# A change to a kernel

A Trainium2 kernel in Tile for eight cores. Each change is traced through the code before it is run; then its result is given, and at the end why.

## The reference

~~~python
import numpy as np
import jax
import jax.numpy as jnp
def _softmax(x, axis=-1):
    return jax.nn.softmax(x, axis=axis)
def _gelu(x):
    return jax.nn.gelu(x, approximate=True)
def _silu(x):
    return jax.nn.silu(x)
def _sigmoid(x):
    return jax.nn.sigmoid(x)
def _layernorm(x, axis=-1, eps=1e-05):
    m = jnp.mean(x, axis=axis, keepdims=True)
    v = jnp.var(x, axis=axis, keepdims=True)
    return (x - m) / jnp.sqrt(v + eps)
def _scatter_add(tgt, idx, src, axis=0):
    return tgt.at[idx].add(src)
def _segment_sum(src, seg, n):
    return jax.ops.segment_sum(src, seg, n)
kernel_name = 'mk_seq_postln_d1_jaxref_r4_0c1eed'
def setup_float32(seed: int=0):
    np.random.seed(seed)
    _w = jnp.asarray
    def _L0_attn_setup():
        import jax, jax.numpy as jnp
        import numpy as np
        B, T, D = (8, 1024, 256)
        LN_EPS = 1e-05
        def _diagonal_ssm_layer(x, Wd, bd, Wi, bi, gamma, beta):
            decays = jax.nn.sigmoid(jnp.einsum('btd,de->bte', x, Wd) + bd)
            inj = jnp.einsum('btd,de->bte', x, Wi) + bi
            def step(h, di):
                d, i = di
                h = d * h + i
                return (h, h)
            h0 = jnp.zeros((x.shape[0], x.shape[2]), dtype=x.dtype)
            _, states = jax.lax.scan(step, h0, (decays.transpose(1, 0, 2), inj.transpose(1, 0, 2)))
            states = states.transpose(1, 0, 2)
            mean = jnp.mean(states, axis=-1, keepdims=True)
            var = jnp.var(states, axis=-1, keepdims=True)
            normed = (states - mean) * jax.lax.rsqrt(var + LN_EPS) * gamma + beta
            return normed + x
        key = jax.random.key(0)
        k0, k1, k2 = jax.random.split(key, 3)
        scale = 0.02
        x = jax.random.normal(k0, (B, T, D), dtype=jnp.float32)
        Wd = jax.random.normal(k1, (D, D), dtype=jnp.float32) * scale
        bd = jnp.full((D,), 1.4, dtype=jnp.float32)
        Wi = jax.random.normal(k2, (D, D), dtype=jnp.float32) * scale
        bi = jnp.zeros((D,), dtype=jnp.float32)
        gamma = jnp.ones((D,), dtype=jnp.float32)
        beta = jnp.zeros((D,), dtype=jnp.float32)
        return {'x': x, 'Wd': Wd, 'bd': bd, 'Wi': Wi, 'bi': bi, 'gamma': gamma, 'beta': beta}
    _L0_attn_in = _L0_attn_setup()
    def _L0_ffn_setup():
        import jax, jax.numpy as jnp
        import numpy as np
        E, K = (8, 4)
        B, S, D = (4, 256, 256)
        H = D * 2 * 4 // 3
        def _swiglu(u, w1, w2, w3):
            h = jnp.einsum('...d,hd->...h', u, w1)
            v = jnp.einsum('...d,hd->...h', u, w2)
            return jnp.einsum('...h,dh->...d', jax.nn.sigmoid(h) * h * v, w3)
        key = jax.random.key(0)
        ks = jax.random.split(key, 9)
        std = 0.02
        return {'x': jax.random.normal(ks[0], (B, S, D), jnp.float32), 'Wg': jax.random.normal(ks[1], (E, D), jnp.float32) * std, 'routing_bias': jnp.zeros((E,), jnp.float32), 'W1': jax.random.normal(ks[2], (E, H, D), jnp.float32) * std, 'W2': jax.random.normal(ks[3], (E, H, D), jnp.float32) * std, 'W3': jax.random.normal(ks[4], (E, D, H), jnp.float32) * std, 'Ws1': jax.random.normal(ks[5], (H, D), jnp.float32) * std, 'Ws2': jax.random.normal(ks[6], (H, D), jnp.float32) * std, 'Ws3': jax.random.normal(ks[7], (D, H), jnp.float32) * std}
    _L0_ffn_in = _L0_ffn_setup()
    _d = {'L0_attn_x': _L0_attn_in['x'], 'L0_attn_Wd': _L0_attn_in['Wd'], 'L0_attn_bd': _L0_attn_in['bd'], 'L0_attn_Wi': _L0_attn_in['Wi'], 'L0_attn_bi': _L0_attn_in['bi'], 'L0_attn_gamma': _L0_attn_in['gamma'], 'L0_attn_beta': _L0_attn_in['beta'], 'L0_ffn_Wg': _L0_ffn_in['Wg'], 'L0_ffn_routing_bias': _L0_ffn_in['routing_bias'], 'L0_ffn_W1': _L0_ffn_in['W1'], 'L0_ffn_W2': _L0_ffn_in['W2'], 'L0_ffn_W3': _L0_ffn_in['W3'], 'L0_ffn_Ws1': _L0_ffn_in['Ws1'], 'L0_ffn_Ws2': _L0_ffn_in['Ws2'], 'L0_ffn_Ws3': _L0_ffn_in['Ws3']}
    _x0 = _d['L0_attn_x']
    _d['L0_attn_x'] = jax.random.normal(jax.random.fold_in(jax.random.key(0), 1), (2, 2048, 256), dtype=_x0.dtype)
    del _x0
    return _d
def reference_float32(L0_attn_x, L0_attn_Wd, L0_attn_bd, L0_attn_Wi, L0_attn_bi, L0_attn_gamma, L0_attn_beta, L0_ffn_Wg, L0_ffn_routing_bias, L0_ffn_W1, L0_ffn_W2, L0_ffn_W3, L0_ffn_Ws1, L0_ffn_Ws2, L0_ffn_Ws3):
    def _L0_attn_ref(x, Wd, bd, Wi, bi, gamma, beta):
        import jax, jax.numpy as jnp
        import numpy as np
        B, T, D = (8, 1024, 256)
        LN_EPS = 1e-05
        def _diagonal_ssm_layer(x, Wd, bd, Wi, bi, gamma, beta):
            decays = jax.nn.sigmoid(jnp.einsum('btd,de->bte', x, Wd) + bd)
            inj = jnp.einsum('btd,de->bte', x, Wi) + bi
            def step(h, di):
                d, i = di
                h = d * h + i
                return (h, h)
            h0 = jnp.zeros((x.shape[0], x.shape[2]), dtype=x.dtype)
            _, states = jax.lax.scan(step, h0, (decays.transpose(1, 0, 2), inj.transpose(1, 0, 2)))
            states = states.transpose(1, 0, 2)
            mean = jnp.mean(states, axis=-1, keepdims=True)
            var = jnp.var(states, axis=-1, keepdims=True)
            normed = (states - mean) * jax.lax.rsqrt(var + LN_EPS) * gamma + beta
            return normed + x
        return _diagonal_ssm_layer(x, Wd, bd, Wi, bi, gamma, beta)
    def _L0_ffn_ref(x, Wg, routing_bias, W1, W2, W3, Ws1, Ws2, Ws3):
        import jax, jax.numpy as jnp
        import numpy as np
        E, K = (8, 4)
        B, S, D = (4, 256, 256)
        H = D * 2 * 4 // 3
        def _swiglu(u, w1, w2, w3):
            h = jnp.einsum('...d,hd->...h', u, w1)
            v = jnp.einsum('...d,hd->...h', u, w2)
            return jnp.einsum('...h,dh->...d', jax.nn.sigmoid(h) * h * v, w3)
        gate = jnp.einsum('bsd,ed->bse', x, Wg) + routing_bias
        _, top_idx = jax.lax.top_k(gate, K)
        mask = jax.nn.one_hot(top_idx, E, dtype=gate.dtype).sum(-2)
        masked_gate = jnp.where(mask > 0, gate, -jnp.inf)
        probs = jax.nn.softmax(masked_gate, axis=-1)
        weights = probs * mask
        out = _swiglu(x, Ws1, Ws2, Ws3)
        h1 = jnp.einsum('bsd,ehd->ebsh', x, W1)
        h2 = jnp.einsum('bsd,ehd->ebsh', x, W2)
        eo = jnp.einsum('ebsh,edh->ebsd', jax.nn.sigmoid(h1) * h1 * h2, W3)
        out = out + jnp.einsum('ebsd,bse->bsd', eo, weights)
        return out
    x = L0_attn_x
    x = _layernorm(x + _L0_attn_ref(x, L0_attn_Wd, L0_attn_bd, L0_attn_Wi, L0_attn_bi, L0_attn_gamma, L0_attn_beta), axis=-1)
    x = _layernorm(x + _L0_ffn_ref(x, L0_ffn_Wg, L0_ffn_routing_bias, L0_ffn_W1, L0_ffn_W2, L0_ffn_W3, L0_ffn_Ws1, L0_ffn_Ws2, L0_ffn_Ws3), axis=-1)
    return x
_drawn_inputs = setup_float32
def setup_float32(seed=0):
    import zlib
    import numpy as np
    out = dict(_drawn_inputs(seed))
    spreads = {'L0_attn_bd': (1.399999976158142, 0.2),
     'L0_attn_bi': (0.0, 0.1),
     'L0_attn_gamma': (1.0, 0.2),
     'L0_attn_beta': (0.0, 0.1),
     'L0_ffn_routing_bias': (0.0, 0.8)}
    factors = {'L0_ffn_Wg': 5.618,
     'L0_ffn_W1': 4.065,
     'L0_ffn_W2': 3.999,
     'L0_ffn_W3': 4.004,
     'L0_ffn_Ws1': 3.615,
     'L0_ffn_Ws2': 3.563,
     'L0_ffn_Ws3': 3.561}
    for name, (base, spread) in spreads.items():
        noise = np.random.default_rng([zlib.crc32(name.encode()), seed]).standard_normal(out[name].shape)
        drawn = base * np.exp(spread * noise) if base else spread * noise
        out[name] = jnp.asarray(drawn.astype(out[name].dtype))
    for name, factor in factors.items():
        out[name] = (out[name] * factor).astype(out[name].dtype)
    return out
def setup_inputs():
    return {k: jnp.asarray(v).astype(jnp.bfloat16) for k, v in setup_float32(0).items()}
def reference(**inputs):
    out = reference_float32(**{k: v.astype(jnp.float32) for k, v in inputs.items()})
    return jax.tree.map(lambda v: v.astype(jnp.bfloat16), out)
~~~

## The kernel

This version passes the check below.

~~~python
import numpy as np
import concourse.bass as bass
from concourse import mybir
BF = mybir.dt.bfloat16
F32 = mybir.dt.float32
ALU = mybir.AluOpType
ACT = mybir.ActivationFunctionType
X = mybir.AxisListType.X
H = 682
D = 256
REM = H - 640
EPS = 1e-5
C8 = ("core_a", "core_b", "hbm")
GROUPS = [list(range(8))]
def input_shard_spec():
    return {
        "L0_attn_x": ("core_a", ("core_b", "hbm"), None),
        "L0_ffn_W1": (C8, None, None),
        "L0_ffn_W2": (C8, None, None),
        "L0_ffn_W3": (C8, None, None),
    }
SHARED = 8
def _tables():
    import ml_dtypes
    sel = np.zeros((128, 3, 128), dtype=ml_dtypes.bfloat16)
    for t in range(3):
        for i in range(3):
            sel[t * 3 + i, t, 42 * i : 42 * i + 42] = 1
    mask = np.zeros((8, 8), dtype=np.float32)
    for p in range(8):
        for r in range(8):
            mask[p, r] = float(r // 4 == p // 4 and r < p)
    return sel, mask
def kernel(tc, ins, outs):
    from contextlib import ExitStack
    with ExitStack() as st:
        eng = mybir.EngineType
        st.enter_context(tc.manual_schedule(engines={eng.PE, eng.Activation, eng.DVE, eng.Pool, eng.SP}))
        _body(tc, ins, outs, st)
def _body(tc, ins, outs, st):
    nc = tc.nc
    x = ins["L0_attn_x"]
    out = outs[0]
    sel_np, mask_np = _tables()
    sel_d = nc.inline_tensor(sel_np, name="k_sel")
    mask_d = nc.inline_tensor(mask_np, name="k_mask")
    sb = st.enter_context(tc.sbuf_pool(name="sb", bufs=1))
    wk = st.enter_context(tc.sbuf_pool(name="wk", bufs=4))
    ps = st.enter_context(tc.psum_pool(name="ps", bufs=4))
    pm_ = st.enter_context(tc.psum_pool(name="pm", bufs=2))
    py = st.enter_context(tc.psum_pool(name="py", bufs=2))
    ident = sb.tile([128, 128], BF, name="ident")
    sel = sb.tile([128, 3, 128], BF, name="sel")
    wT = sb.tile([128, 4, 128], BF, name="wT")
    mask = sb.tile([128, 8], F32, name="mask")
    xrow = sb.tile([128, 4, D], BF, name="xrow")
    wd = sb.tile([128, 2, D], BF, name="wd")
    wi = sb.tile([128, 2, D], BF, name="wi")
    bd = sb.tile([128, 2], BF, name="bd")
    bi = sb.tile([128, D], BF, name="bi")
    rb = sb.tile([128, 8], BF, name="rb")
    gam = sb.tile([128, D], BF, name="gam")
    bet = sb.tile([128, D], BF, name="bet")
    wgn = sb.tile([8, D], BF, name="wgn")
    wgT = sb.tile([128, 2, 8], BF, name="wgT")
    w1s = sb.tile([128, 6, D], BF, name="w1s")
    w2s = sb.tile([128, 6, D], BF, name="w2s")
    w3s = sb.tile([128, 2, H], BF, name="w3s")
    w1o = sb.tile([128, 6, D], BF, name="w1o")
    w2o = sb.tile([128, 6, D], BF, name="w2o")
    w3o = sb.tile([128, 2, H], BF, name="w3o")
    stage = sb.tile([128, 5, 768], BF, name="stage")
    stage_s = sb.tile([128, 5, 768], BF, name="stage_s")
    stage_r = sb.tile([128, 6, REM], BF, name="stage_r")
    recv = [sb.tile([128, 8, 768], BF, name=f"recv{c}") for c in range(5)]
    recv_r = sb.tile([128, 9, 6, REM], BF, name="recv_r")
    wrem = sb.tile([128, 6, 384], BF, name="wrem")
    warm = sb.tile([128, 512], BF, name="warm")
    cs = sb.tile([128, 4], F32, name="cs")
    crecv = sb.tile([128, 8, 4], F32, name="crecv")
    w3rem = sb.tile([126, 3, D], BF, name="w3rem")
    orow = sb.tile([128, 4, D], BF, name="orow")
    obuf = [sb.tile([128, 8, D], BF, name=f"obuf{i}") for i in range(4)]
    zero = sb.tile([128, 512], F32, name="zero")
    def load(q, dst, src):
        q.dma_start(out=dst, in_=src)
    def rows(a):
        return a[0:640, :].rearrange("(t p) d -> p t d", p=128)
    def bcast(a):
        return a.unsqueeze(0).to_broadcast([128, D])
    own = [ins["L0_ffn_W1"][0], ins["L0_ffn_W2"][0], ins["L0_ffn_W3"][0]]
    shr = [ins["L0_ffn_Ws1"][:, :], ins["L0_ffn_Ws2"][:, :], ins["L0_ffn_Ws3"][:, :]]
    nc.vector.memset(bi[:], 0.0)
    nc.vector.memset(warm[:], 1.0)
    xv = x[0].rearrange("(t p) d -> p t d", p=128)
    load(nc.scalar, bi[0:1, :], ins["L0_attn_bi"][:].unsqueeze(0))
    load(nc.sync, xrow[:], xv)
    nc.scalar.preload_act_table(ACT.Sigmoid)
    load(nc.sync, wd[:], ins["L0_attn_Wd"][:].rearrange("(k p) e -> p k e", p=128))
    load(nc.sync, wi[:], ins["L0_attn_Wi"][:].rearrange("(k p) e -> p k e", p=128))
    load(nc.scalar, bd[:], ins["L0_attn_bd"][:].rearrange("(k p) -> p k", p=128))
    load(nc.scalar, bet[:], bcast(ins["L0_attn_beta"][:]))
    load(nc.sync, w1o[:, 0:5, :], rows(own[0]))
    load(nc.sync, w2o[:, 0:5, :], rows(own[1]))
    load(nc.sync, w3o[:], own[2].rearrange("(k p) h -> p k h", p=128))
    load(nc.scalar, wgn[:], ins["L0_ffn_Wg"][:, :])
    load(nc.scalar, gam[:], bcast(ins["L0_attn_gamma"][:]))
    load(nc.scalar, rb[:], ins["L0_ffn_routing_bias"][:].unsqueeze(0).to_broadcast([128, 8]))
    pid = nc.sync.partition_id()
    load(nc.sync, mask[:], mask_d[bass.ds(pid, 1), :].to_broadcast([128, 8]))
    load(nc.sync, w1s[:, 0:5, :], rows(shr[0]))
    load(nc.sync, w2s[:, 0:5, :], rows(shr[1]))
    def late_loads():
        load(nc.sync, w3s[:], shr[2].rearrange("(k p) h -> p k h", p=128))
        for w, a in ((w1o, own[0]), (w2o, own[1]), (w1s, shr[0]), (w2s, shr[1])):
            load(nc.sync, w[0:REM, 5, :], a[640:H, :])
        load(nc.sync, sel[:], sel_d[:, :, :])
    nc.gpsimd.memset(ident[:], 1.0)
    nc.gpsimd.affine_select(
        ident[:], ident[:], pattern=[[-1, 128]], compare_op=ALU.is_equal, fill=0.0, base=0, channel_multiplier=1
    )
    nc.gpsimd.memset(zero[:], 0.0)
    nc.gpsimd.memset(wrem[:, :, 378:384], 0.0)
    nc.gpsimd.memset(wT[:], 0.0)
    nhalf = sb.tile([128, 1], F32, name="nhalf")
    nc.vector.memset(nhalf[:], -0.5)
    cc = st.enter_context(
        tc.collective(
            replica_groups=GROUPS,
            shared_outs=[
                crecv[:],
                *[r[:] for r in recv],
                recv_r[:, 0:8],
                *[o[:] for o in obuf],
            ],
            sems=15,
        )
    )
    s_carry, s_w, s_r, s_o = cc.sems[0], cc.sems[1:6], cc.sems[6:8], cc.sems[8:15]
    def warm_up(n):
        pw = pm_.tile([128, 512], F32, name="pwarm", tag="m")
        for _ in range(n):
            nc.tensor.matmul(pw[:], warm[:, 0:128], warm[:], start=True, stop=True)
    warm_up(4)
    xT = sb.tile([128, 2, 512], BF, name="xT")
    pd = [py.tile([128, 512], F32, name="pd", tag="y") for _ in range(2)]
    pi = [ps.tile([128, 512], F32, name="pi", tag="h") for _ in range(2)]
    xpt = [ps.tile([128, 512], BF, name="pt", tag="h") for _ in range(2)]
    bdf = sb.tile([128, 2], F32, name="bdf")
    dec = sb.tile([128, 2, 512], F32, name="dec")
    hl = sb.tile([128, 2, 512], BF, name="hl")
    pp = sb.tile([128, 2, 512], BF, name="pp")
    def bias(m):
        nc.tensor.matmul(pi[m][:], bi[:, m * 128 : (m + 1) * 128], warm[:], start=False, stop=True)
    for k in range(2):
        for t in range(4):
            nc.tensor.transpose(xpt[k][:, t * 128 : (t + 1) * 128], xrow[:, t, k * 128 : (k + 1) * 128], ident[:])
        nc.vector.tensor_copy(xT[:, k, :], xpt[k][:])
    nc.vector.tensor_copy(bdf[:], bd[:])
    for m in range(2):
        for w, p in ((wd, pd[m]), (wi, pi[m])):
            for k in range(2):
                nc.tensor.matmul(
                    p[:], w[:, k, m * 128 : (m + 1) * 128], xT[:, k, :], start=(k == 0), stop=(w is wd and k == 1)
                )
        bias(m)
        nc.scalar.activation(dec[:, m, :], pd[m][:], ACT.Sigmoid, bias=bdf[:, m : m + 1])
        nc.vector.tensor_tensor_scan(hl[:, m, :], dec[:, m, :], pi[m][:], 0.0, ALU.mult, ALU.add)
    xb = sb.tile([128, 4, D], F32, name="xb")
    def make_xb(t0):
        v = xb[:, t0 : t0 + 2, :]
        nc.gpsimd.tensor_scalar(v, xrow[:, t0 : t0 + 2, :], 2.0, None, ALU.mult)
        nc.gpsimd.tensor_tensor(v, v, bet[:].unsqueeze(1).to_broadcast([128, 2, D]), ALU.add)
    make_xb(0)
    dec2 = sb.tile([128, 2, 256], F32, name="dec2")
    for m in range(2):
        nc.gpsimd.tensor_tensor(dec2[:, m, :], dec[:, m, 0:256], dec[:, m, 256:512], ALU.mult)
    def transpose_rem(w1, w2, w3, dst):
        pt = pm_.tile([128, 4, REM], BF, name="pwr", tag="m")
        for i, w in enumerate((w1, w2)):
            for k in range(2):
                nc.tensor.transpose(
                    pt[:, 2 * i + k, :], w[0:REM, 5, k * 128 : (k + 1) * 128], ident[0:REM, 0:REM]
                )
        nc.scalar.copy(dst[:, 0:4, :], pt[:])
        nc.scalar.copy(dst[:, 4:6, :], w3[:, :, 640:H])
    def transpose_w12(c, w1, w2, pt):
        for i, w in enumerate((w1, w2)):
            for k in range(2):
                nc.tensor.transpose(
                    pt[:, (2 * i + k) * 128 : (2 * i + k + 1) * 128], w[:, c, k * 128 : (k + 1) * 128], ident[:]
                )
    def transpose_w3(c, w3, pt):
        for k in range(2):
            nc.tensor.transpose(pt[:, k * 128 : (k + 1) * 128], w3[:, k, c * 128 : (c + 1) * 128], ident[:])
    def transpose_own(c):
        pt = pm_.tile([128, 768], BF, name="pw", tag="m")
        transpose_w12(c, w1o, w2o, pt)
        transpose_w3(c, w3o, pt[:, 512:768])
        nc.scalar.copy(stage[:, c, :], pt[:])
    def transpose_shared(c):
        pt = pm_.tile([128, 512], BF, name="pws", tag="m")
        transpose_w12(c, w1s, w2s, pt)
        nc.scalar.copy(stage_s[:, c, 0:512], pt[:])
    def transpose_shared_w3(c0, c1, copy):
        pt = ps.tile([128, c1 - c0, 256], BF, name="pws3", tag="h")
        for c in range(c0, c1):
            transpose_w3(c, w3s, pt[:, c - c0, :])
        copy(stage_s[:, c0:c1, 512:768], pt[:])
    nc.vector.tensor_copy(cs[:, 2:4], hl[:, :, 511])
    nc.vector.tensor_reduce(cs[:, 0:2], dec2[:], X, ALU.mult)
    inc = cc.remote_dma_broadcast_einops(
        crecv[:], cs[:], remote_sem=s_carry, repeat="R p f -> S p R f"
    )
    cc.wait_inc(s_carry, inc, acquire=[crecv[:]])
    junk = sb.tile([1, 4], F32, name="junk")
    load(nc.sync, junk[:], cs[0:1, :])
    late_loads()
    for m in range(2):
        nc.vector.tensor_tensor_scan(pp[:, m, :], dec[:, m, :], zero[:], 1.0, ALU.mult, ALU.add)
    def send_chunk(c):
        inc = cc.remote_dma_broadcast_einops(recv[c][:], stage[:, c, :], remote_sem=s_w[c], repeat="R p f -> S p R f")
        cc.wait_inc(s_w[c], inc, acquire=[recv[c][:]])
    for c in range(5):
        transpose_own(c)
        if c < 4:
            send_chunk(c)
        if c == 0:
            make_xb(2)
    def send_rem():
        inc = cc.remote_dma_broadcast_einops(
            recv_r[:, 0:8].rearrange("p r j f -> p r (j f)"),
            stage_r[:].rearrange("p j f -> p (j f)"),
            remote_sem=s_r[0],
            repeat="R p f -> S p R f",
        )
        cc.wait_inc(s_r[0], inc, acquire=[recv_r[:, 0:8]])
    pst = [py.tile([128, 2, D], F32, name="pst", tag="y") for _ in range(2)]
    def states(t, src, rhs, first, last):
        for m in range(2):
            nc.tensor.matmul(
                pst[t // 2][:, t % 2, m * 128 : (m + 1) * 128],
                src[:, m, t * 128 : (t + 1) * 128],
                rhs[m],
                start=(first and t % 2 == 0 and m == 0),
                stop=last,
                skip_group_check=True,
            )
    for t in range(4):
        states(t, hl, [ident[:], ident[:]], True, False)
    pg = pm_.tile([128, 2, 8], BF, name="pg", tag="m")
    for k in range(2):
        nc.tensor.transpose(pg[:, k, :], wgn[:, k * 128 : (k + 1) * 128], ident[0:8, 0:8])
    nc.scalar.copy(wgT[:], pg[:])
    nc.scalar.preload_act_table(ACT.Abs_reciprocal_sqrt)
    transpose_shared(0)
    pmk = sb.tile([128, 8, 2], F32, name="pmk")
    hm = sb.tile([128, 8, 2], F32, name="hm")
    mb = mask[:].unsqueeze(2).to_broadcast([128, 8, 2])
    nc.vector.scalar_tensor_tensor(pmk[:], crecv[:, :, 0:2], 1.0, mb, ALU.subtract, ALU.mult)
    nc.vector.tensor_tensor(hm[:], crecv[:, :, 2:4], mb, ALU.mult)
    nc.vector.tensor_scalar(pmk[:], pmk[:], 1.0, None, ALU.add)
    car = sb.tile([128, 2, 8], F32, name="car")
    for m in range(2):
        nc.vector.tensor_tensor_scan(car[:, m, :], pmk[:, :, m], hm[:, :, m], 0.0, ALU.mult, ALU.add)
    dcar = [sb.tile([128, 128], BF, name=f"dcar{m}") for m in range(2)]
    for m in range(2):
        nc.vector.tensor_scalar(dcar[m][:], ident[:], car[:, m, 7:8], None, ALU.mult)
    for t in range(4):
        states(t, pp, [dcar[0][:], dcar[1][:]], False, True)
    def make_wrem():
        nc.gpsimd.tensor_copy(
            wrem[:, :, 0:378].rearrange("p j (e f) -> p j e f", e=9), recv_r[:].rearrange("p e j f -> p j e f")
        )
    x1 = [sb.tile([128, D], BF, name=f"x1_{t}") for t in range(4)]
    x1T = [sb.tile([128, 2, 128], BF, name=f"x1T{t}") for t in range(4)]
    S = [dict() for _ in range(4)]
    def stats(src):
        stt = wk.tile([128, 6], F32, name="stt")
        mv = wk.tile([128, 2], F32, name="mv", bufs=8)
        nc.vector.bn_stats(stt[:], src)
        nc.vector.bn_aggr(mv[:], stt[:])
        return mv
    def rstd(mv, eng):
        rs = wk.tile([128, 1], F32, name="rs", bufs=8)
        eng.tensor_scalar(rs[:], mv[:, 1:2], EPS, None, ALU.add)
        nc.gpsimd.tensor_tensor(rs[:], rs[:], nhalf[:], ALU.pow)
        return rs
    eps_t = sb.tile([128, 1], F32, name="eps_t")
    nc.gpsimd.memset(eps_t[:], EPS)
    def rstd_act(mv):
        rs = wk.tile([128, 1], F32, name="rs", bufs=8)
        nc.scalar.activation(rs[:], mv[:, 1:2], ACT.Abs_reciprocal_sqrt, bias=eps_t[:])
        return rs
    def neg_mean(mv, rs, eng):
        nm = wk.tile([128, 1], F32, name="nm", bufs=8)
        eng.tensor_scalar(nm[:], mv[:, 0:1], -1.0, None, ALU.mult)
        eng.tensor_tensor(nm[:], nm[:], rs[:], ALU.mult)
        return nm
    def pst_of(t):
        return pst[t // 2][:, t % 2, :]
    def stats_a(key, t, src):
        stt = wk.tile([128, 6], F32, name="stt")
        nc.vector.bn_stats(stt[:], src)
        S[t][key] = stt
    def stats_b(key, t):
        mv = wk.tile([128, 2], F32, name="mv", bufs=8)
        nc.vector.bn_aggr(mv[:], S[t][key][:])
        S[t][key] = mv
    def stats_c(key, t, eng=nc.vector):
        mv = S[t][key]
        S[t][key] = mv, (rstd_act(mv) if eng == "act" else rstd(mv, eng))
    def lnBa(t):
        stats_a("st1", t, pst_of(t))
    def lnBb(t):
        stats_b("st1", t)
    def lnBc(t, eng=nc.vector):
        stats_c("st1", t, eng)
    def lnEa(t):
        stats_a("st2", t, S[t]["r1"][:])
    def lnEb(t):
        stats_b("st2", t)
    def lnEc(t, eng=nc.vector):
        stats_c("st2", t, eng)
    def lnC(t):
        t1 = wk.tile([128, D], F32, name="t1")
        nc.vector.scalar_tensor_tensor(t1[:], pst_of(t), S[t]["st1"][0][:, 0:1], gam[:], ALU.subtract, ALU.mult)
        S[t]["t1"] = t1
    def lnD(t):
        r1 = wk.tile([128, D], F32, name="r1")
        nc.vector.scalar_tensor_tensor(r1[:], S[t]["t1"][:], S[t]["st1"][1][:], xb[:, t, :], ALU.mult, ALU.add)
        S[t]["r1"] = r1
    def lnCD(t):
        mv, rs = S[t]["st1"]
        nm = neg_mean(mv, rs, nc.gpsimd)
        r1 = wk.tile([128, D], F32, name="r1")
        nc.scalar.activation(r1[:], pst_of(t), ACT.Identity, bias=nm[:], scale=rs[:])
        S[t]["r1"] = r1
    def lnCD2(t):
        r1 = S[t]["r1"]
        nc.gpsimd.tensor_tensor(r1[:], r1[:], gam[:], ALU.mult)
        nc.gpsimd.tensor_tensor(r1[:], r1[:], xb[:, t, :], ALU.add)
    def lnE(t, eng=nc.vector):
        mv = stats(S[t]["r1"][:])
        S[t]["st2"] = mv, rstd(mv, eng)
    def lnF(t):
        mv, rs = S[t]["st2"]
        nc.vector.tensor_scalar(x1[t][:], S[t]["r1"][:], mv[:, 0:1], rs[:], ALU.subtract, ALU.mult)
    def lnF_act(t):
        mv, rs = S[t]["st2"]
        nm = neg_mean(mv, rs, nc.gpsimd)
        nc.scalar.activation(x1[t][:], S[t]["r1"][:], ACT.Identity, bias=nm[:], scale=rs[:])
    def lnG(t):
        pxt = pm_.tile([128, 2, 128], BF, name="pxt", tag="m")
        for k in range(2):
            nc.tensor.transpose(pxt[:, k, :], x1[t][:, k * 128 : (k + 1) * 128], ident[:])
        S[t]["pxt"] = pxt
    def lnH(t, copy=nc.scalar.copy):
        copy(x1T[t][:], S[t]["pxt"][:])
    w8 = sb.tile([128, 4, 8], F32, name="w8")
    wB = [sb.tile([128, 3, 128], BF, name=f"wB{t}") for t in range(4)]
    R = [None] * 4
    def router0(t0, n):
        r = {}
        pgate = pm_.tile([128, n, 8], F32, name="pgate", tag="m")
        for i in range(n):
            for k in range(2):
                nc.tensor.matmul(
                    pgate[:, i, :], x1T[t0 + i][:, k, :], wgT[:, k, :], start=(i == 0 and k == 0), stop=(k == 1),
                    skip_group_check=True,
                )
        r["gs"] = wk.tile([128, n, 8], F32, name="gs")
        nc.vector.tensor_tensor(r["gs"][:], pgate[:], rb[:].unsqueeze(1).to_broadcast([128, n, 8]), ALU.add)
        for nm, sh, dt in (("mx", 8, F32), ("msk", 8, F32), ("ex", 8, F32), ("den", 8, F32), ("sm", 1, F32), ("w9", 9, BF)):
            r[nm] = wk.tile([128, n, sh], dt, name=nm)
        nc.gpsimd.memset(r["w9"][:, :, 8:9], 1.0)
        R[t0] = r
    def router_ops(t0, n):
        r = R[t0]
        gs, mx, msk, ex, den, sm = (r[k] for k in ("gs", "mx", "msk", "ex", "den", "sm"))
        wt = w8[:, t0 : t0 + n, :]
        def bc(v):
            return v.to_broadcast([128, n, 8])
        V = nc.vector
        return [
            lambda: [V.max(mx[:, i, :], gs[:, i, :]) for i in range(n)],
            lambda: V.tensor_tensor(msk[:], gs[:], bc(mx[:, :, 3:4]), ALU.is_ge),
            lambda: V.tensor_tensor(gs[:], gs[:], bc(mx[:, :, 0:1]), ALU.subtract),
            lambda: nc.scalar.activation(ex[:], gs[:], ACT.Tanh, scale=0.5),
            lambda: V.tensor_scalar(den[:], ex[:], -1.0, 1.0, ALU.mult, ALU.add),
            lambda: V.reciprocal(den[:], den[:]),
            lambda: V.scalar_tensor_tensor(ex[:], ex[:], 1.0, den[:], ALU.add, ALU.mult),
            lambda: V.tensor_tensor(ex[:], ex[:], msk[:], ALU.mult),
            lambda: V.tensor_reduce(sm[:, :, 0], ex[:], X, ALU.add),
            lambda: V.reciprocal(sm[:], sm[:]),
            lambda: V.tensor_tensor(wt, ex[:], bc(sm[:]), ALU.mult),
            lambda: nc.gpsimd.tensor_copy(r["w9"][:, :, 0:8], wt),
        ]
    def router3(t0, n):
        pwt = pm_.tile([9, n * 128], BF, name="pwt", tag="m")
        for i in range(n):
            nc.tensor.transpose(pwt[:, i * 128 : (i + 1) * 128], R[t0]["w9"][:, i, :], ident[:])
        nc.scalar.copy(wT[0:9, t0 : t0 + n, :], pwt[:].rearrange("p (n f) -> p n f", n=n))
    def make_wB(t):
        pb = pm_.tile([128, 3, 128], F32, name="pb", tag="m")
        for i in range(3):
            nc.tensor.matmul(pb[:, i, :], sel[:, i, :], wT[:, t, :], start=(i == 0), stop=True, skip_group_check=True)
        nc.scalar.copy(wB[t][:], pb[:])
    def make_w3rem():
        p3 = pm_.tile([126, 3, D], BF, name="p3", tag="m")
        for i in range(3):
            for k in range(2):
                nc.tensor.transpose(
                    p3[:, i, k * 128 : (k + 1) * 128], wrem[:, 4 + k, 126 * i : 126 * (i + 1)], ident[:]
                )
        nc.scalar.copy(w3rem[:], p3[:])
    acc = [sb.tile([128, D], F32, name=f"acc{t}") for t in range(4)]
    accp = sb.tile([128, D], F32, name="accp")
    ycur = [None]
    def lhs(c, e, j):
        if c == 5:
            return wrem[:, j, 126 * e : 126 * e + 128]
        if e == SHARED:
            return stage_s[:, c, j * 128 : (j + 1) * 128]
        return recv[c][:, e, j * 128 : (j + 1) * 128]
    def up(g, mid=None):
        t, tiles = g
        n = 128 * len(tiles)
        hh = [ps.tile([128, 512], F32, name=f"h{i}", tag="h") for i in range(2)]
        for i in range(2):
            for q, (c, e, _, _) in enumerate(tiles):
                for k in range(2):
                    nc.tensor.matmul(
                        hh[i][:, q * 128 : (q + 1) * 128],
                        lhs(c, e, 2 * i + k),
                        x1T[t][:, k, :],
                        start=(q == 0 and k == 0),
                        stop=(k == 1),
                        skip_group_check=True,
                    )
            if mid is not None and i == 0:
                mid()
        s = wk.tile([128, 512], BF, name="s")
        nc.scalar.activation(s[:, 0:n], hh[0][:, 0:n], ACT.Silu)
        a = wk.tile([128, 512], BF, name="a")
        nc.vector.tensor_tensor(a[:, 0:n], hh[1][:, 0:n], s[:, 0:n], ALU.mult)
        if tiles[-1][0] == 5:
            q = [tl[0] for tl in tiles].index(5)
            nc.vector.tensor_tensor(
                a[:, q * 128 : n], a[:, q * 128 : n], wB[t][:].rearrange("p i f -> p (i f)"), ALU.mult
            )
        return a
    def combine(t, e, y):
        if isinstance(e, tuple):
            e, first = e
            tmp = accp if first else wk.tile([128, D], F32, name="tmp")
            nc.scalar.activation(tmp[:], y, ACT.Copy, scale=w8[:, t, e : e + 1])
            if not first:
                nc.gpsimd.tensor_tensor(accp[:], accp[:], tmp[:], ALU.add)
        elif e == "init":
            nc.vector.tensor_tensor(acc[t][:], y, x1[t][:], ALU.add)
        elif e == "add":
            nc.vector.tensor_tensor(acc[t][:], y, acc[t][:], ALU.add)
        else:
            nc.vector.scalar_tensor_tensor(acc[t][:], y, w8[:, t, e : e + 1], acc[t][:], ALU.mult, ALU.add)
    def down(g, a):
        t, tiles = g
        for q, (c, e, first, last) in enumerate(tiles):
            n = 126 if c == 5 else 128
            if first:
                ycur[0] = py.tile([128, 512], F32, name="y", tag="y")
            y = ycur[0][:, 0:D]
            if c == 5:
                rhs = w3rem[:, e, :]
            elif e == SHARED:
                rhs = stage_s[:, c, 512:768]
            else:
                rhs = recv[c][:, e, 512:768]
            nc.tensor.matmul(y, a[0:n, q * 128 : (q + 1) * 128], rhs, start=first, stop=last is not None)
            if last is not None:
                combine(t, last, y)
    def unit(tiles, key):
        return [(c, e, i == 0, key if i == len(tiles) - 1 else None) for i, (c, e) in enumerate(tiles)]
    def fours(t, tiles):
        assert len(tiles) % 4 == 0
        return [(t, tiles[i : i + 4]) for i in range(0, len(tiles), 4)]
    S4 = unit([(c, SHARED) for c in range(4)], "init")
    SR = unit([(4, SHARED), (5, 0), (5, 1), (5, 2)], "add")
    def experts(chunks):
        return [x for e in range(8) for x in unit([(c, e) for c in chunks], e)]
    def fin1(t, eng=nc.gpsimd):
        mv = stats(acc[t][:])
        S[t]["st3"] = mv, (rstd_act(mv) if eng == "act" else rstd(mv, eng))
    ov = out[:, :, :].rearrange("b s d -> (b s) d").rearrange("(r t p) d -> t p r d", r=8, t=4, p=128)
    def fin2(t, parts=1):
        mv, rs = S[t]["st3"]
        nc.vector.tensor_scalar(orow[:, t, :], acc[t][:], mv[:, 0:1], rs[:], ALU.subtract, ALU.mult)
        for q in range(parts):
            p = slice(q * 128 // parts, (q + 1) * 128 // parts)
            inc = cc.remote_dma_broadcast_einops(
                obuf[t][p], orow[p, t, :], remote_sem=s_o[t + q], repeat="R p f -> S p R f"
            )
            cc.wait_inc(s_o[t + q], inc, acquire=[obuf[t][p]])
            (nc.sync, nc.scalar)[q % 2].dma_start(out=ov[t][p], in_=obuf[t][p])
    hooks = {}
    def at(i, f, *a):
        hooks.setdefault(i, []).append((f, a))
    def s4(t):
        return [(t, S4)]
    def sr(t):
        return [(t, SR)]
    lnBa(0)
    lnBb(0)
    lnBc(0, "act")
    transpose_shared(1)
    transpose_shared(2)
    transpose_shared(3)
    lnC(0)
    lnD(0)
    lnEa(0)
    lnBa(1)
    lnEb(0)
    lnBb(1)
    lnEc(0, "act")
    nc.scalar.preload_act_table(ACT.Silu)
    lnBc(1)
    lnC(1)
    lnF(0)
    warm_up(5)
    lnG(0)
    warm_up(1)
    lnD(1)
    lnH(0, nc.vector.tensor_copy)
    lnEa(1)
    router0(0, 1)
    r0 = router_ops(0, 1)
    lnEb(1)
    r0[0]()
    lnEc(1)
    lnBa(2)
    r0[1]()
    lnBb(2)
    r0[2]()
    lnBc(2, nc.gpsimd)
    lnF(1)
    send_chunk(4)
    lnBa(3)
    lnBb(3)
    lnBc(3, nc.gpsimd)
    A = [([(0, e), (1, e)], e) for e in (0, 1)]
    A += [([(0, e), (1, e), (2, e)], e) for e in range(2, 8)]
    A += [([(2, 0), (3, 0)], 0)]
    B = [([(4, 0)], 0), ([(2, 1), (3, 1), (4, 1)], 1)]
    B += [([(3, e), (4, e)], e) for e in range(2, 8)]
    on_pool = [i for i in range(5, len(A) + len(B)) if i % 2]
    units = [
        unit(tl, (e, i == on_pool[0]) if i in on_pool else e) for i, (tl, e) in enumerate(A + B)
    ]
    A = [q for u in units[: len(A)] for q in u]
    B = [q for u in units[9:] for q in u]
    groups = s4(0) + s4(1) + fours(0, A) + s4(2) + s4(3) + fours(0, B)
    u0 = up(groups[0])
    r0[3]()
    transpose_shared_w3(0, 2, nc.scalar.copy)
    lnG(1)
    lnH(1)
    for f in r0[4:7]:
        f()
    transpose_shared_w3(2, 4, nc.vector.tensor_copy)
    u1 = up(groups[1])
    lnCD(2)
    lnCD(3)
    lnCD2(2)
    for f in r0[7:9]:
        f()
    down(groups[0], u0)
    for f in r0[9:]:
        f()
    def late_rem():
        transpose_rem(w1o, w2o, w3o, stage_r)
        transpose_rem(w1s, w2s, w3s, recv_r[:, SHARED])
    at(2, lnCD2, 3)
    at(4, lnEa, 2)
    at(4, transpose_shared, 4)
    at(4, lnEb, 2)
    at(4, lnEc, 2, nc.gpsimd)
    at(5, lnF_act, 2)
    at(5, lnEa, 3)
    at(5, transpose_shared_w3, 4, 5, nc.scalar.copy)
    at(5, lnEb, 3)
    at(5, lnEc, 3, nc.gpsimd)
    at(6, lnG, 2)
    at(6, lnH, 2)
    at(6, lnF_act, 3)
    at(7, lnG, 3)
    at(7, lnH, 3)
    at(8, late_rem)
    at(8, send_rem)
    at(9, router0, 1, 3)
    for i in range(6):
        at(10 + i, lambda i=i: [f() for f in router_ops(1, 3)[2 * i : 2 * i + 2]])
    at(16, router3, 0, 1)
    at(16, router3, 1, 3)
    for t in range(4):
        at(17 + t // 2, make_wB, t)
    at(13, make_wrem)
    at(len(groups) + 1, lambda: nc.gpsimd.tensor_tensor(acc[0][:], acc[0][:], accp[:], ALU.add))
    for t in range(1, 4):
        n = len(groups)
        at(n + 1 + 2 * (t == 2), fin1, t - 1) if t > 1 else None
        at(n + 2 + 2 * (t == 2), fin2, t - 1) if t > 1 else None
        if t == 2:
            groups += sr(2) + sr(3)
        groups += fours(t, experts(range(5)))
        if t == 1:
            at(len(groups) - 1, make_w3rem)
            groups += sr(0) + sr(1)
            at(len(groups) + 0, fin1, 0)
            at(len(groups) + 1, fin2, 0)
    pend = [(groups[1], u1)]
    for i, g in enumerate(groups):
        if i < 2:
            continue
        pend.append((g, up(g)))
        for f, a in hooks.get(i, []):
            f(*a)
        if len(pend) > 1:
            down(*pend.pop(0))
    nc.scalar.preload_act_table(ACT.Abs_reciprocal_sqrt)
    down(*pend.pop(0))
    fin1(3, "act")
    fin2(3, 4)
~~~

## The check

Each version is built for the chip and then run in the instruction-level simulator with its race detector on. The run must end, and the outputs must be finite and agree with the reference within bounds. A version can fail by a data race, a semaphore race, a deadlock, NaN or inf, wrong values, a read of memory that it has not written, or a refusal by the build. The simulator fills memory that was never written with NaN and refuses most reads of bytes that still belong to an earlier tile. Tile gives a tile its slot at its first write; tiles of one tag take their slots in the order in which the code first writes them, while other ready work may be reordered; a deadlock over slots is found when the kernel is built.

## Change 1, to the kernel above

~~~diff
--- before.py
+++ after.py
@@ -442,7 +442,7 @@
                 mid()
         s = wk.tile([128, 512], BF, name="s")
         nc.scalar.activation(s[:, 0:n], hh[0][:, 0:n], ACT.Silu)
-        a = wk.tile([128, 512], BF, name="a")
+        a = wk.tile([128, 512], BF, name="a", bufs=8)
         nc.vector.tensor_tensor(a[:, 0:n], hh[1][:, 0:n], s[:, 0:n], ALU.mult)
         if tiles[-1][0] == 5:
             q = [tl[0] for tl in tiles].index(5)
@@ -547,39 +547,72 @@
     lnBa(3)
     lnBb(3)
     lnBc(3, nc.gpsimd)
-    A = [([(0, e), (1, e)], e) for e in (0, 1)]
-    A += [([(0, e), (1, e), (2, e)], e) for e in range(2, 8)]
-    A += [([(2, 0), (3, 0)], 0)]
-    B = [([(4, 0)], 0), ([(2, 1), (3, 1), (4, 1)], 1)]
-    B += [([(3, e), (4, e)], e) for e in range(2, 8)]
-    on_pool = [i for i in range(5, len(A) + len(B)) if i % 2]
-    units = [
-        unit(tl, (e, i == on_pool[0]) if i in on_pool else e) for i, (tl, e) in enumerate(A + B)
+    LO, HI = (0, 1, 2, 3), (4, 5, 6, 7)
+    def q4(c, es):
+        return (0, [(c, e, False, None) for e in es])
+    groups = [
+        *s4(0), q4(0, LO), *s4(1), q4(1, LO), q4(0, HI), q4(1, HI), q4(2, HI), q4(2, LO),
+        *s4(2), *s4(3), q4(3, LO), q4(3, HI), q4(4, LO), q4(4, HI),
     ]
-    A = [q for u in units[: len(A)] for q in u]
-    B = [q for u in units[9:] for q in u]
-    groups = s4(0) + s4(1) + fours(0, A) + s4(2) + s4(3) + fours(0, B)
-    u0 = up(groups[0])
+    acts = {}
+    NQ = len(groups)
+    def down_unit(e, chunks, pool=None):
+        y = py.tile([128, 512], F32, name="y", tag="y")[:, 0:D]
+        for i, c in enumerate(chunks):
+            a = acts[c, e // 4]
+            q = e % 4
+            nc.tensor.matmul(
+                y, a[:, q * 128 : (q + 1) * 128], recv[c][:, e, 512:768], start=i == 0, stop=i == len(chunks) - 1
+            )
+        combine(0, e if pool is None else (e, pool), y)
+    def up_q(i):
+        t, tiles = groups[i]
+        a = up(groups[i], mids.get(i))
+        if tiles[0][1] == SHARED:
+            acts["s", t] = groups[i], a
+        else:
+            acts[tiles[0][0], tiles[0][1] // 4] = a
+    def down_s(t):
+        down(*acts["s", t])
+    P2, P3 = (0, 1), (0, 1, 2)
+    T2, T3 = (3, 4), (2, 3, 4)
+    downs = {
+        2: [(down_s, 0)],
+        3: [(down_s, 1)],
+        4: [(down_unit, 0, P2), (down_unit, 1, P2)],
+        5: [(down_unit, 2, P2), (down_unit, 3, P2)],
+        7: [(down_unit, 4, P3, True), (down_unit, 5, P3)],
+        8: [(down_unit, 6, P3, False), (down_unit, 7, P3)],
+        9: [(down_s, 2)],
+        10: [(down_s, 3)],
+        13: [(down_unit, 0, T3), (down_unit, 1, T3, False), (down_unit, 2, T3)],
+        14: [(down_unit, 3, T3, False), (down_unit, 4, T2), (down_unit, 5, T2, False)],
+        15: [(down_unit, 6, T2), (down_unit, 7, T2, False)],
+    }
+    mids = {1: lambda: lnG(1)}
+    up_q(0)
     r0[3]()
     transpose_shared_w3(0, 2, nc.scalar.copy)
-    lnG(1)
+    up_q(1)
     lnH(1)
     for f in r0[4:7]:
         f()
     transpose_shared_w3(2, 4, nc.vector.tensor_copy)
-    u1 = up(groups[1])
-    lnCD(2)
-    lnCD(3)
-    lnCD2(2)
-    for f in r0[7:9]:
-        f()
-    down(groups[0], u0)
-    for f in r0[9:]:
-        f()
+    def more():
+        lnCD(2)
+        lnCD(3)
+        lnCD2(2)
+        for f in r0[7:9]:
+            f()
+    def more2():
+        for f in r0[9:]:
+            f()
+        lnCD2(3)
     def late_rem():
         transpose_rem(w1o, w2o, w3o, stage_r)
         transpose_rem(w1s, w2s, w3s, recv_r[:, SHARED])
-    at(2, lnCD2, 3)
+    at(2, more)
+    at(3, more2)
     at(4, lnEa, 2)
     at(4, transpose_shared, 4)
     at(4, lnEb, 2)
@@ -617,12 +650,17 @@
             groups += sr(0) + sr(1)
             at(len(groups) + 0, fin1, 0)
             at(len(groups) + 1, fin2, 0)
-    pend = [(groups[1], u1)]
+    pend = []
     for i, g in enumerate(groups):
         if i < 2:
             continue
-        pend.append((g, up(g)))
+        if i < NQ:
+            up_q(i)
+        else:
+            pend.append((g, up(g)))
         for f, a in hooks.get(i, []):
+            f(*a)
+        for f, *a in downs.get(i, []):
             f(*a)
         if len(pend) > 1:
             down(*pend.pop(0))
~~~

### Trace

1. The diff, hunk by hunk.
 - `a = wk.tile([128, 512], BF, name="a", bufs=8)`: tag `a` grows from 4 slots to 8, 1024 B per partition each.
 - The lists `A`, `B`, `on_pool` and `units` go. `groups` becomes 14 entries, built with `q4(c, es)`: one chunk, four experts per group.
 - New `acts`, `NQ`, `down_unit`, `up_q`, `down_s`, `downs`, `mids`. They touch tag `y` (2 PSUM slots), `recv[c]`, `acc[0]`, `accp` and `w8`.
 - `lnG(1)` moves into the middle of `up_q(1)`. `lnCD(2)`, `lnCD(3)`, `lnCD2(2)` and `r0[7:9]` move to hook 2; `r0[9:]` and `lnCD2(3)` move to hook 3.
 - The main loop starts with `pend = []`, calls `up_q(i)` for `i < NQ`, then runs hooks, then `downs`, then the pending `down`. No semaphore changes.

2. Group indices. 0 is shared tile 0; 1 is (0,LO); 2 is shared tile 1; 3 is (1,LO); 4 (0,HI); 5 (1,HI); 6 (2,HI); 7 (2,LO); 8 and 9 are shared tiles 2 and 3; 10 (3,LO); 11 (3,HI); 12 (4,LO); 13 (4,HI). So `NQ` is 14. The old list also had 2 + 6 + 2 + 4 = 14 groups, so the later hook indices keep their meaning relative to the `up` calls.

3. Can a slot of `a` be taken while its old tile is still to be read? a0 is last read at trip 2, a1 and a3 at 5, a2 at 3, a4, a5, a6 at 8, and a7 = (2,LO) by `(down_unit, 3, T3, False)` at trip 14, written before `up` of trip 15. a8 to a15 are first written at trips 8 to 15, and each finds a slot whose old tile has had its last read. Every old reader precedes the new first write, so no slot cycle arises. The growth is 4 KiB; the named `sb` tiles sum to about 165 KB and `wk` to under 30 KB, against roughly 208 KiB usable, so space is not close.

4. Is each activation made before its down projection? At trip 4, units 0 and 1 with `P2` read `acts[0,0]` and `acts[1,0]`, from groups 1 and 3. At trip 7, `P3` reads (0,1), (1,1), (2,1), from groups 4 to 6. At trip 13, `T3` reads (2,0), (3,0), (4,0), from groups 7, 10, 12. At trips 14 and 15, `T2` reads (3,1), (4,1), from groups 11 and 13. Experts 0 to 3 cover chunks {0,1} and {2,3,4}; experts 4 to 7 cover {0,1,2} and {3,4}. Every full chunk is projected once; the remainder chunk still comes from `sr(0)`.

5. Are the slots of tag `y` safe? `pst[0]` and `pst[1]` hold them first. `pst[0]` is last read by `lnC(1)`; `pst[1]` by `lnCD(2)` and `lnCD(3)` in `more`, which hook 2 runs ahead of `down_s(0)` in `downs[2]`. Each `down_unit` opens and closes its own group with `start=i == 0` and the matching stop, then `combine` reads it. The first `ycur` tile that stays open across calls is from group 14, at the end of trip 15, after that trip's `downs`. No two open groups share a bank.

6. Tags `h` and `m` around `up_q(1)`. Group 0 takes two `h` slots, `pws3` the third, group 1's first tile the fourth, and its second tile reuses group 0's first. That one is released by the Silu of group 0, earlier on ScalarE than anything depending on group 1. `lnG(1)` takes one `m` slot and `lnH(1)` reads it before any further `m` tile. `x1[1]` is written by `lnF(1)` before. This closes with no cycle.

7. Operands of `combine`. `w8[:, 0, :]` is written in `more2` at hook 3; its first use is at trip 4. `acc[0]` is initialised by `down_s(0)` at trip 2, before the first add. `accp` is first written by `(down_unit, 4, P3, True)` at trip 7, and the first add to it, expert 6, is at trip 8. For tiles 2 and 3, `x1` and `x1T` come from hooks 5 to 7, ahead of groups 8 and 9. Nothing is read unwritten.

8. When is `accp` merged? The line is `at(len(groups) + 1, lambda: nc.gpsimd.tensor_tensor(acc[0][:], acc[0][:], accp[:], ALU.add))`, evaluated while `groups` has 14 entries, so hook 15. Previously the last full-chunk group of tile 0, 13, was projected through `pend` at the end of trip 14, so hook 15 came after all adds to `accp`. Now `downs[15]` holds `(down_unit, 6, T2), (down_unit, 7, T2, False)`, and the loop runs `hooks.get(i, [])` before `downs.get(i, [])`. Does the merge therefore precede an add to `accp`?

9. By hand, trip 15: `up` of group 15; hooks, including the last `router_ops` pair and `acc[0] += accp`; then unit 6, whose plain key adds directly to `acc[0]` on VectorE and is kept; then unit 7 with key `(7, False)`. That takes the tuple branch: `tmp = w8[:,0,7]*y` on ScalarE and `accp += tmp` on Pool. The merge is already traced, so the dependency tracking orders this write after the merge's read. No later line reads `accp`: `fin1(0)` reads only `acc[0]`. Expert 7's chunks 3 and 4 are lost for tile 0. There is no race here, just a dropped term.

10. Size of the loss. It affects the first 128 of each core's 512 tokens, wherever expert 7 is among the top four. It drops 256 of 682 hidden units of that expert. With weights near 0.08, the partial output is of order 1 before the routing weight, so about 0.2 to 0.5 against a row whose spread is about 2. That is far above bf16 rounding and touches an appreciable share of rows. The exact bounds are not printed.

11. Weighing. Slots, PSUM groups, coverage and first writes all close. The one fault is certain on every schedule: program order puts the `accp` merge of hook 15 ahead of the last `accp` add in `downs[15]`. The run should end cleanly with finite outputs that differ from the reference in tile 0 of every core. The forecast is wrong values; a pass would require bounds loose enough to hide the missing expert share.

Verdict before the run: it gives wrong values (chance of passing: 5 in 100).

### Result

The version gave wrong values.

~~~text
AssertionError: relative error 5.364984e-02 > 2e-2
assert 0.05364983748443044 < 0.02
~~~

## Trying a fix

Steps 8 and 9 of the trace found this fault: the merge at hook 15 precedes the `accp` add of expert 7 in `downs[15]`. The message's relative error 5.364984e-02 against 2e-2 fits that dropped term. The repair here places the merge after `downs[15]`.

~~~diff
--- before.py
+++ after.py
@@ -638,5 +638,5 @@
         at(17 + t // 2, make_wB, t)
     at(13, make_wrem)
-    at(len(groups) + 1, lambda: nc.gpsimd.tensor_tensor(acc[0][:], acc[0][:], accp[:], ALU.add))
+    at(len(groups) + 2, lambda: nc.gpsimd.tensor_tensor(acc[0][:], acc[0][:], accp[:], ALU.add))
     for t in range(1, 4):
         n = len(groups)
~~~

The merge moves to hook 16, after both units of `downs[15]`, so it reads all seven `accp` contributions. The tile 0 remainder group is 24 and `fin1(0)` runs at hook 26, so the merge still precedes the final statistics. No tile, slot or semaphore is added. The remaining risk is a second numerical fault hidden under the first; the coverage count of every expert and chunk gives no sign of one. Chance of passing: 93 in 100.

The patched version passed the check.

The run confirms that moving the merge one hook later is enough for values within the bound; the patched version was not run on a chip. This cures the fault and keeps the change's new order and its tables. The merge only comes one trip later. "all seven `accp` contributions" is wrong: there are six, from experts 4 and 6 with `P3`, 1 and 3 with `T3`, 5 and 7 with `T2`.

## Why change 1 failed

A side accumulator's merge must follow its last add in program order, because the dependency tracking keeps the order in which the code is traced and cannot restore a term added after the merge's read. The hook index counts trips, and its place inside a trip matters as well.

Before the change the last full-chunk group of tile 0 was projected through `pend` at the end of the trip before the merge, which protected the sum. A chip executing the failing order would lose the same term (not run).

The trace in hindsight. The forecast was right, by the real cause; steps 8 and 9 decided it. One clause of step 5 is false: `pst[0]` and `pst[1]` do not hold the `y` slots first, since `pd[0]` and `pd[1]` took them earlier and were read by the Sigmoid; nothing turns on it.

Recounted: 2 + 6 + 2 + 4 = 14 old groups; slot 7 of `a` is held by group 7 until trip 14; named `sb` tiles come to about 165 KB; the first `ycur` tile left open is group 14's, at trip 15.

The first result settles step 10's doubt, which rested on an estimate because the bound was not printed: the loss exceeds the bound about 2.7 times. A rough estimate of 0.15 relative error per affected row, in about one row of eight, gives near 0.053 if the measure is a root mean square over all rows. The pass of the patched version, which moves the merge and nothing else, bears out the cause and fits the closings on slots, PSUM groups and first writes.

To carry over. When accumulation work is moved from a delayed queue to a per-trip table, recompute the trip of the last add to each side accumulator and check that the merge, including its place among the hooks and table entries of the same trip, still comes after it.
